# A change to a kernel

A Trainium2 kernel in raw Bass. Each change is traced through the code before it is run; then its result is given, and at the end why.

## The inputs

From the reference program:

~~~python
kernel_name = 'mk_xattn_ffn_d2_seqx_r4_72b4b3'
~~~

The reference program's inputs, by name, type and shape:

~~~text
x: float32 [8, 256, 256]
ctx_1024: float32 [8, 256, 256]
fside_Bx16xSxS2_0: float32 [8, 16, 256, 256]
mask_Bx1xSxS2_ik1: int32 [8, 1, 256, 256]
L0_xattn_W: float32 [256, 256]
L0_xattn_b: float32 [256]
L0_ffn_weight: float32 [256, 256]
L1_xattn_Wq: float32 [256, 256]
L1_xattn_Wk: float32 [256, 256]
L1_xattn_Wv: float32 [256, 256]
L1_xattn_Wo: float32 [256, 256]
L1_xattn_W1: float32 [1024, 256]
L1_xattn_b1: float32 [1024]
L1_xattn_W2: float32 [256, 1024]
L1_xattn_b2: float32 [256]
L1_xattn_g1: float32 [256]
L1_xattn_be1: float32 [256]
L1_xattn_g2: float32 [256]
L1_xattn_be2: float32 [256]
L1_ffn_Wr: float32 [256, 8]
L1_ffn_W1: float32 [8, 256, 1024]
L1_ffn_b1: float32 [8, 1024]
L1_ffn_W2: float32 [8, 1024, 256]
L1_ffn_b2: float32 [8, 256]
~~~

## The kernel

This version passes the check below. Parts that the changes do not touch are left out, as marked.

~~~python
from contextlib import ExitStack
import numpy as np
import concourse.bass as bass
from concourse import mybir
ALU = mybir.AluOpType
ACT = mybir.ActivationFunctionType
AX_X = mybir.AxisListType.X
F32 = mybir.dt.float32
F32R = mybir.dt.float32r
BF16 = mybir.dt.bfloat16
FP16 = mybir.dt.float16
I32 = mybir.dt.int32
U32 = mybir.dt.uint32
P = 128
NB, SEQ, D = 8, 256, 256
H, DK = 16, 16
QT = SEQ // P
DC = D // P
FF = 1024
FC = FF // P
NTILE = NB * QT
E = 8
CAP = max(4, -(-NB * SEQ * 2 // E))
ST = CAP // P
PAIRS = H // 2
UNITS = QT * PAIRS
# ... lines 27 to 35 left out
GROUP, SLOTS = 4, 4
A, C = "A", "C"
SEGMENTS = ("A0", "A1", "A2", "C0", "A3", "C1", "A4", "C2", "A5", "C3", "A6", "C4", "A7", "C5", "C6", "C7")
PLACE = {(name[0], int(name[1])): g for g, name in enumerate(SEGMENTS)}
ALL_UNITS = len(SEGMENTS) * UNITS
LAST_SLOT = ALL_UNITS + 2 * UNITS
def slots_of(b):
    a, c = PLACE[A, b] * UNITS, PLACE[C, b] * UNITS
    early, late = a - UNITS, c - UNITS
    at = dict(
# ... lines 46 to 52 stand in the diff
        oc=c + 21, wo=(c + 22, c + 23), y=c + 23, ln_f_apply=c + 24, z=c + 26, yb=c + 25,
        f1=tuple(c + 16 + n for n in (12, 13, 14, 15, 16, 17, 18, 19)),
        f1_copy=tuple(c + 16 + n for n in (13, 15, 17, 19)), gelu=c + 37,
        f2=tuple(c + 32 + n for n in (7, 8, 11, 12, 13, 14, 15, 16)),
        y_ffn=c + 48, ln_g=c + 49, g_scale=c + 50, x3=c + 51, ln_r=c + 53, ln_r_apply=c + 56,
        xr=c + 58, logit=c + 59, logit_copy=c + 59,
    )
    if b == 0:
# ... lines 61 to 69 stand in the diff
    end = ALL_UNITS
    if b == 5:
        at.update(f2=tuple(c + 32 + n for n in (7, 7, 8, 8, 9, 9, 10, 10)), y_ffn=c + 42, ln_g=c + 42, g_scale=c + 43,
                  x3=c + 44, ln_r=c + 45, ln_r_apply=c + 46, xr=end, logit=end + 1, logit_copy=end + 1)
    if b == 6:
        at.update(f1=tuple(end - n for n in (5, 5, 4, 4, 3, 3, 2, 2)), f1_copy=(end - 4, end - 3, end - 2, end - 1),
                  gelu=end + 1, f2=tuple(end + n for n in (3, 5, 5, 6, 6, 6, 8, 8)), y_ffn=end + 9, ln_g=end + 9,
                  g_scale=end + 10, x3=end + 11, ln_r=end + 12, ln_r_apply=end + 13, xr=end + 16, logit=end + 17,
                  logit_copy=end + 16)
    if b == 7:
        at.update(oc=end + 2, wo=(end + 4, end + 4), y=end + 4, ln_f_apply=end + 5, yb=end + 6, z=end + 7,
# ... lines 81 to 84 left out
AT = [slots_of(b) for b in range(NB)]
def wait(eng, sem, value):
    if not (isinstance(value, int) and value <= 0):
        eng.wait_ge(sem, value)
def build(nc, a, out):
    with ExitStack() as ctx:
# ... lines 91 to 96 left out
        normed_dram = nc.dram_tensor("normed_dram", [NB * SEQ, D], F32).ap()
        parts_dram = nc.dram_tensor("parts_dram", [2, 2, P, DC, SEQ], F32).ap()
# ... lines 99 to 131 left out
        ctxT = {k: lay(f"ctxT_{k}", [P, DC, SEQ]) for k in (A, C)}
        v_raw = {k: lay(f"v_raw_{k}", [P, QT, D]) for k in (A, C)}
# ... lines 134 to 137 left out
        part_h, part_l = lay("part_h", [P, DC, SEQ], F32R), lay("part_l", [P, DC, SEQ], F32R)
        q_stack, k_stack = {}, {}
        q_stack[0] = lay("q_stack_0", [P, 2, 4, DC, SEQ], F32R)
        k_stack[0] = lay("k_stack_0", [P, 4, DC, SEQ], F32R)
        q_stack[1] = lay("q_stack_1", [P, 2, 4, DC, SEQ], F32R)
# ... lines 143 to 150 left out
        nrmT = lay("nrmT", [P, DC, SEQ])
# ... lines 152 to 164 left out
        w_v = lay("w_v", [P, DC, D])
# ... lines 166 to 179 left out
        k_stack[1] = lay("k_stack_1", [P, 4, DC, SEQ], F32R)
# ... lines 181 to 224 left out
        ps_m = [psum(f"ps_m{i}") for i in range(2)]
        ld = {n: sem(f"ld_{n}") for n in ("x0", "x1", "x", "w_b", "rows", "w", "const", "ctxT_A", "ctxT_C", "v_A", "mask",
                                          "bias0", "bias1", "bias2", "bias3", "k_stack", "q_stack", "w1e", "w2e", "b2e", "moe_const")}
# ... lines 228 to 244 left out
        sems = {n: sem(n) for n in (
            "part_h", "part_l", "out_h", "out_l", "q_zero_0", "q_zero_1",
            "warm_set", "x_biased", "qa_T", "mask_ready", "va_step", "va_ready",
            "oa_T", "oa_T_copied", "wa_out", "x1_ready",
            "hb_T", "hb_T_copied", "had_out", "q_step", "q_int_ready", "q_int_T", "q_int_T_copied",
            "tern_out", "yq_ready", "x2_ready",
            "k_out", "v_out", "v_copied", "vc_step", "vc_ready",
# ... lines 252 to 262 left out
        S = sems
# ... lines 264 to 275 left out
        def pe_tokens(bank, actT, weight, t):
            for c in range(DC):
                ins = nc.tensor.matmul(bank[:, t * D:(t + 1) * D], actT[:, c, t * P:(t + 1) * P],
                                       weight[:, c, :], start=(c == 0), stop=(c == DC - 1))
            return ins
        def pe_features(bank, actT, weight, o):
            for c in range(DC):
                ins = nc.tensor.matmul(bank[:, o * SEQ:(o + 1) * SEQ], weight[:, c, o * P:(o + 1) * P],
                                       actT[:, c, :], start=(c == 0), stop=(c == DC - 1))
            return ins
        def flat(tile):
            return tile[:, :, :].rearrange("p c q -> p (c q)")
        def mask_of(b):
# ... lines 289 to 294 stand in the diff
            return 2 * PLACE[kind, b] + "kq".index(which)
        def unit_heads(u):
            return [u % PAIRS * 2, u % PAIRS * 2 + 1]
        def segment(U):
            g, u = divmod(U, UNITS)
            return SEGMENTS[g][0], int(SEGMENTS[g][1]), g, u
        def pe_scores(pe, U):
            kind, b, g, u = segment(U)
            qt = u // PAIRS
            if u == 0:
                pe.wait_ge(ld["k_stack"], (g + 1) * (16 * K_LOADS))
                pe.wait_ge(ld["q_stack"], (g + 1) * (16 * Q_LOADS))
            wait(pe, neg_ready, U - 1)
            for i, h in enumerate(unit_heads(u)):
                c, j = divmod(h // 2, 4)
                ins = nc.tensor.matmul(ps_s[U % 2][:, i * SEQ:(i + 1) * SEQ],
                                       q_stack[g % 2][:, h % 2, j, c, qt * P:(qt + 1) * P],
                                       k_stack[g % 2][:, j, c, :], start=True, stop=True)
# ... lines 313 to 322 left out
        def pe_values(pe, U):
            kind, b, g, u = segment(U)
# ... lines 325 to 327 left out
            if u == 0:
                pe.wait_ge(S["va_ready"] if kind == A else S["vc_ready"], b + 1)
            if u % 4 == 0:
                wait(pe, o_copied, U // 4 - 1)
            for i, h in enumerate(unit_heads(u)):
                col = h % 8 * VW
                n = 0
                for kb in range(QT):
                    for part in (p_hi, p_lo):
                        ins = nc.tensor.matmul(ps_o[half][:, col:col + VW],
                                               part[:, U % 4, (i * QT + kb) * P:(i * QT + kb + 1) * P],
# ... lines 339 to 342 left out
        def pe_prepare_a(pe, t, b):
            if t == AT[b]["q_a"]:
# ... lines 345 to 347 left out
                if b > 0:
                    pe.wait_ge(S["part_l"], part_number(A, b, "k"))
                if b == 3:
                    pe.wait_ge(S["v_copied"], 1)
# ... lines 352 to 354 left out
        def pe_rest(pe, t, b):
            at = AT[b]
            if t == at["oa"]:
                wait(pe, o_ready, PLACE[A, b] * 4 + 4)
# ... lines 359 to 361 left out
                if b == 1:
                    pe.wait_ge(S["part_l"], part_number(C, 0, "k") + 1)
# ... lines 364 to 367 left out
                if b == 7:
                    pe.wait_ge(S["part_l"], part_number(C, 6, "k") + 1)
                pe_transposes(ps_m[0], attn, ident, S["oa_T"])
            for n in range(2):
                if t == at["wa"][n]:
                    if n == 0:
                        pe.wait_ge(S["oa_T_copied"], b + 1)
                    ins = pe_tokens(ps_m[0], attnT, w_a, n)
                    if n == 1:
# ... lines 377 to 382 stand in the diff
                    if n == 0:
                        pe.wait_ge(S["hb_T_copied"], b + 1)
                    ins = pe_tokens(ps_m[0], nrmT, had, n)
                    if n == 1:
                        ins.then_inc(S["had_out"], 1)
            if t == at["qi"]:
                pe.wait_ge(S["q_int_ready"], b + 1)
                for c in range(DC):
                    for n in range(QT):
# ... lines 392 to 394 left out
            if t == at["tern"]:
                pe.wait_ge(S["q_int_T_copied"], b + 1)
                pe_tokens(ps_m[0], q_intT, w_b_ternT, 0)
                pe_tokens(ps_m[0], q_intT, w_b_ternT, 1).then_inc(S["tern_out"], 1)
        def pe_prepare_c(pe, t, b):
            at = AT[b]
            for n in range(2):
                if t == at["k"][n]:
                    if n == 0:
                        pe.wait_ge(ld["ctxT_C"], b * 16 + 16)
# ... lines 405 to 410 left out
                    ins = pe_features(ps_m[0], ctxT[C], w_k, n)
                    if n == 1:
                        ins.then_inc(S["k_out"], 1)
            if t == at["xc"]:
                pe.wait_ge(ln_done["C"], b + 1)
                if b < 2:
                    pe.wait_ge(S["part_l"], part_number(A, b + 2, "q") + 1)
# ... lines 418 to 420 left out
                    pe.wait_ge(S["yf_ready"], b - 1 if b < 6 else 5)
                pe_transposes(ps_m[1], norm_c(b), ident, S["xc_T"])
            for n in range(2):
                if t == at["q"][n]:
                    if n == 0:
                        pe.wait_ge(S["xc_T_copied"], b + 1)
                    ins = pe_features(ps_m[1], nrmT_c, w_q, n)
                    if n == 1:
                        ins.then_inc(S["q_out"], 1)
# ... lines 430 to 437 stand in the diff
            at = AT[b]
            if t == at["oc"]:
                wait(pe, o_ready, PLACE[C, b] * 4 + 4)
                if b == 5:
                    pe.wait_ge(S["part_l"], part_number(C, 7, "k") + 1)
                if b < 5:
                    pe.wait_ge(S["part_l"], part_number(C, b + 1, "k") + 1)
                if b > 5:
                    pe.wait_ge(S["f1_copied"], 4 * b - 1)
                pe_transposes(ps_m[0], attn, ident, S["oc_T"])
            for n in range(2):
                if t == at["wo"][n]:
                    if n == 0:
                        pe.wait_ge(S["oc_T_copied"], b + 1)
                    ins = pe_tokens(ps_m[0], attnT, w_o, n)
                    if n == 1:
                        ins.then_inc(S["wo_out"], 1)
            if t == at["z"]:
                pe.wait_ge(ln_done["F"], b + 1)
                pe_transposes(ps_m[0], nrm["F"], ident, S["z_T"])
            for hc in range(FC if b < NB - 1 else 0):
                if t == at["f1"][hc]:
                    if hc == 0:
# ... lines 461 to 467 stand in the diff
                            pe.wait_ge(S["yf_ready"], b)
                    if hc == 4:
                        pe.wait_ge(S["f1_copied"], 4 * b + 1)
                    if hc == 6:
                        pe.wait_ge(S["f1_copied"], 4 * b + 2)
                    for c in range(DC):
                        ins = nc.tensor.matmul(ps_m[hc // 2 % 2][:, (hc % 2) * SEQ:(hc % 2 + 1) * SEQ],
                                               w_1[:, c, hc * P:(hc + 1) * P], nrmT[:, c, :],
                                               start=(c == 0), stop=(c == DC - 1))
                    if hc % 2 == 1:
                        ins.then_inc(S["f1_out"], 1)
            for n in range(FC if b < NB - 1 else 0):
                if t == at["f2"][n]:
                    if n == 0:
                        pe.wait_ge(S["gelu_done"], b + 1)
                        if b < 4:
                            pe.wait_ge(S["part_l"], part_number(A, b + 4, "q") + 1)
                        if b == 4:
                            pe.wait_ge(S["v_copied"], 7)
                        if b > 5:
                            pe.wait_ge(S["logit_ready"], b)
                    tile, quarter = divmod(n, 4)
                    for hc in (2 * quarter, 2 * quarter + 1):
                        ins = nc.tensor.matmul(ps_m[1][:, tile * D:(tile + 1) * D], hidT[:, hc, tile * P:(tile + 1) * P],
                                               w_2[:, hc, :], start=(hc == 0), stop=(hc == FC - 1))
                    if n == FC - 1:
                        ins.then_inc(S["f2_out"], 1)
            if b == NB - 1:
# ... lines 496 to 503 stand in the diff
                    pe.wait_ge(S["yf_ready"], 7)
                if b == 7:
                    pe.wait_ge(S["logit_ready"], 7)
                pe_transposes(ps_m[1], nrm["R"], ident, S["xr_T"])
            if t == at["logit"]:
                pe.wait_ge(S["xr_T_copied"], b + 1)
                for n in range(QT):
                    for c in range(DC):
                        ins = nc.tensor.matmul(ps_m[1][:, n * E:(n + 1) * E], nrmT_c[:, c, n * P:(n + 1) * P],
# ... lines 513 to 515 left out
        def pe_last_ffn(pe, t):
            b = NB - 1
# ... lines 518 to 542 left out
        def pe_layers(pe):
            for t in range(-UNITS, LAST_SLOT):
                if t == 0:
                    pe_scores(pe, 0)
                    pe_scores(pe, 1)
                if 0 <= t < ALL_UNITS:
                    if t + 2 < ALL_UNITS:
                        pe_scores(pe, t + 2)
                    pe_prob_transposes(pe, t)
                if LAG <= t < ALL_UNITS + LAG:
                    pe_values(pe, t - LAG)
                pe_start(pe, t)
                for b in range(NB):
                    pe_prepare_a(pe, t, b)
                    pe_rest(pe, t, b)
                    pe_prepare_c(pe, t, b)
                    pe_finish(pe, t, b)
        def ve_ln_stats(ve, k, b, src):
            for t in range(QT):
                ins = nc.vector.bn_stats(st6[k][:, t, :], src(t))
            ins.then_inc(ln_bn[k], 1)
            ve.wait_ge(ln_bn[k], b + 1)
            for t in range(QT):
                ins = nc.vector.bn_aggr(mv[k][:, t, :], st6[k][:, t, :])
            ins.then_inc(ln_stats[k], 1)
        nrm_used = {"A": S["qa_T"], "B": S["hb_T"], "C": S["xc_T"], "F": S["z_T"], "G": S["x3_ready"], "R": S["xr_T"]}
        def ve_ln_apply(ve, k, b, src, dst=None):
            dst = nrm[k] if dst is None else dst
            ve.wait_ge(ln_rstd[k], b + 1)
# ... lines 572 to 582 left out
        def ve_neg_scores(ve, U):
            kind, b, g, u = segment(U)
            qt = u // PAIRS
            slot, round_ = u // 2 % SLOTS, u // 2 // SLOTS
            if u == 0 and kind == A:
                ve.wait_ge(S["mask_ready"], b + 1)
            if u % 2 == 0 and kind == C:
# ... lines 590 to 592 left out
            for i, h in enumerate(unit_heads(u)):
                add = mask_of(b)[:, qt, :] if kind == A else bias_t[:, slot, h % GROUP, :]
# ... lines 595 to 602 left out
        def ve_part_low(ve, n, src, scale):
            wait(ve, S["out_l"], n * 16)
            ve.wait_ge(S["part_h"], n + 1)
            nc.vector.scalar_tensor_tensor(flat(part_l), src, scale, flat(part_h).bitcast(F32),
                                           ALU.mult, ALU.subtract).then_inc(S["part_l"], 1)
        def ve_prepare_a(ve, t, b):
# ... lines 609 to 611 left out
                ve_ln_stats(ve, "A", b, xtile(b))
            if t == at["k_a"] and b == 0:
                ve.wait_ge(S["part_h"], 1)
                nc.vector.tensor_tensor(part_l[:, :, :], ctxT[A][:, :, :], part_h[:, :, :].bitcast(F32),
                                        ALU.subtract).then_inc(S["part_l"], 1)
            if t == at["ln_a_apply"]:
                ve_ln_apply(ve, "A", b, xtile(b))
            if t == at["q_a_low"]:
                ve_part_low(ve, part_number(A, b, "q"), ps_m[1][:, :], DK ** -0.5)
        def ve_rest(ve, t, b):
            at = AT[b]
            if t == at["x1"]:
                ve.wait_ge(S["x_biased"], b + 1)
                ve.wait_ge(S["wa_out"], b + 1)
                nc.vector.tensor_tensor(xpair(b), tokens(ps_m[0]), xpair(b), ALU.add).then_inc(S["x1_ready"], 1)
                ve.wait_ge(S["x1_ready"], b + 1)
                ve_ln_stats(ve, "B", b, xtile(b))
            if t == at["ln_b_apply"]:
                ve_ln_apply(ve, "B", b, xtile(b))
            if t == at["quant"][0]:
                step = b * 4
                ve.wait_ge(S["had_out"], b + 1)
                nc.vector.tensor_reduce(q_amax[:, :], tokens(ps_m[0]), AX_X,
                                        ALU.max, apply_absolute_value=True).then_inc(S["q_step"], 1)
                ve.wait_ge(S["q_step"], step + 1)
                nc.vector.tensor_scalar(q_scale[:, :], q_amax[:, :], 1e-5, 1.0 / 7.0,
# ... lines 638 to 650 stand in the diff
                ve.wait_ge(S["q_capped"], b + 1)
                wait(ve, S["q_int_T"], b)
                nc.vector.tensor_scalar(q_int[:, :, :], q_rnd[:, :, :], -8.0, None,
                                        ALU.max).then_inc(S["q_int_ready"], 1)
            if t == at["yq"]:
                ve.wait_ge(S["tern_out"], b + 1)
                for n in range(QT):
                    ins = nc.vector.scalar_tensor_tensor(y_quant[:, n, :], ps_m[0][:, n * D:(n + 1) * D],
                                                         q_scale[:, n:n + 1], w_b_row[:, :], ALU.mult, ALU.mult)
                ins.then_inc(S["yq_ready"], 1)
        def ve_prepare_c(ve, t, b):
            at = AT[b]
            if t == at["ln_c"]:
                ve.wait_ge(S["x2_ready"], b + 1)
                ve_ln_stats(ve, "C", b, xtile(b))
            if t == at["ln_c_apply"]:
                if b == NB - 1:
                    ve.wait_ge(S["qa_T"], NB)
                else:
                    wait(ve, S["xq_kept"], b)
                ve_ln_apply(ve, "C", b, xtile(b), norm_c(b))
            if t == at["k_low"]:
                ve_part_low(ve, part_number(C, b, "k"), ps_m[0][:, :], 1.0)
            if t == at["q_low"]:
                ve_part_low(ve, part_number(C, b, "q"), ps_m[1][:, :], DK ** -0.5)
        def ve_finish(ve, t, b):
# ... lines 677 to 685 left out
            if t == at["y_ffn"]:
                ve.wait_ge(S["yb_ready"], b + 1)
                ve.wait_ge(S["f2_out"], b + 1)
                if b < NB - 1:
# ... lines 690 to 698 left out
            if t == at["g_scale"] and b < NB - 1:
                ve_ln_apply(ve, "G", b, lambda n: y_of(b)[:, n, :])
            if t == at["g_scale"] and b == NB - 1:
# ... lines 702 to 731 left out
        def ve_layers(ve):
            for t in range(-UNITS, LAST_SLOT):
# ... lines 734 to 744 left out
                for b in range(NB):
# ... lines 746 to 748 left out
                for b in range(NB):
# ... lines 750 to 761 left out
        def ac_part_high(ac, n, src, scale):
            wait(ac, S["part_l"], n)
            wait(ac, S["out_h"], n * 16)
            nc.scalar.activation(flat(part_h), src, ACT.Copy, scale=scale).then_inc(S["part_h"], 1)
        def ac_prepare_a(ac, t, b):
            at = AT[b]
            if t == at["k_a"]:
                ac.wait_ge(ld["ctxT_A"], b * 16 + 16)
                ac_part_high(ac, part_number(A, b, "k"), flat(ctxT[A]), 1.0)
            if t == at["q_a"]:
                ac.wait_ge(S["qa_T"], b + 1)
                ac_part_high(ac, part_number(A, b, "q"), ps_m[1][:, :], DK ** -0.5)
        def ac_rest(ac, t, b):
            at = AT[b]
            if t == at["oa"]:
                ac.wait_ge(S["oa_T"], b + 1)
                nc.scalar.copy(flat(attnT), ps_m[0][:, :]).then_inc(S["oa_T_copied"], 1)
            if t == at["hb"]:
                ac.wait_ge(S["hb_T"], b + 1)
                nc.scalar.copy(flat(nrmT), ps_m[0][:, :]).then_inc(S["hb_T_copied"], 1)
            if t == at["qi"]:
                ac.wait_ge(S["q_int_T"], b + 1)
                nc.scalar.copy(flat(q_intT), ps_m[0][:, 0:256].bitcast(BF16)).then_inc(S["q_int_T_copied"], 1)
        def ac_prepare_c(ac, t, b):
            at = AT[b]
            if t == at["k_high"]:
                ac.wait_ge(S["k_out"], b + 1)
                ac_part_high(ac, part_number(C, b, "k"), ps_m[0][:, :], 1.0)
            if t == at["xc"]:
                ac.wait_ge(S["xc_T"], b + 1)
                nc.scalar.copy(flat(nrmT_c), ps_m[1][:, :]).then_inc(S["xc_T_copied"], 1)
            if t == at["q_high"]:
                ac.wait_ge(S["q_out"], b + 1)
                ac_part_high(ac, part_number(C, b, "q"), ps_m[1][:, :], DK ** -0.5)
# ... lines 796 to 802 stand in the diff
                ac.wait_ge(S["oc_T"], b + 1)
                nc.scalar.copy(flat(attnT), ps_m[0][:, :]).then_inc(S["oc_T_copied"], 1)
            if t == at["z"]:
                ac.wait_ge(S["z_T"], b + 1)
                for c in range(DC):
                    ins = nc.scalar.activation(nrmT[:, c, :], ps_m[0][:, c * SEQ:(c + 1) * SEQ], ACT.Identity,
                                               bias=cols[:, DC + c:DC + c + 1], scale=cols[:, c:c + 1])
                ins.then_inc(S["z_T_copied"], 1)
            for n in range(FC // 2 if b < NB - 1 else 0):
# ... lines 812 to 825 left out
            for n in range(FC // 2 if b == NB - 1 else 0):
# ... lines 827 to 834 left out
            if t == at["xr"]:
                ac.wait_ge(S["xr_T"], b + 1)
                nc.scalar.copy(flat(nrmT_c), ps_m[1][:, :]).then_inc(S["xr_T_copied"], 1)
        def ac_o_copy(ac, half):
# ... lines 839 to 841 left out
            nc.scalar.copy(o_raw[:, i, :, :].rearrange("p h v -> p (h v)"), ps_o[i][:, 0:8 * VW]).then_inc(o_copied, 1)
        def ac_layers(ac):
            for t in range(-UNITS, LAST_SLOT):
                if t == ALL_UNITS:
                    nc.scalar.activation(warm[:, 1:2], warm[:, 0:1], ACT.Gelu)
                if t == 0:
                    ac_exp(ac, 0)
                if 0 <= t < ALL_UNITS:
                    if t + 1 < ALL_UNITS:
                        ac_exp(ac, t + 1)
                    ac_high_part(ac, t)
                if half_at(t) is not None:
                    ac_o_copy(ac, half_at(t))
# ... lines 855 to 860 stand in the diff
        def po_rstd(po, k, b):
            po.wait_ge(ln_stats[k], b + 1)
            nc.gpsimd.tensor_scalar(var_eps[k][:, :], mv[k][:, :, 1], EPS, None, ALU.add).then_inc(ln_eps[k], 1)
            po.wait_ge(ln_eps[k], b + 1)
            nc.gpsimd.tensor_tensor(rstd[k][:, :], var_eps[k][:, :], half_neg[:, :], ALU.pow).then_inc(ln_rstd[k], 1)
        def po_split_values(po, k, b, n, step_sem, ready_sem):
            raw = v_raw[k][:, :, :].rearrange("p t (h d) -> p t h d", h=H)
            rest = v_rest[:, :, :].rearrange("p t (h d) -> p t h d", h=H)
            part = [v_parts[PLACE[k, b] % 2][:, :, :, i * DK:(i + 1) * DK] for i in range(3)]
            if n > 0:
                po.wait_ge(step_sem, 4 * b + n)
            for t in range(QT):
                if n == 0:
                    ins = nc.gpsimd.tensor_copy(part[0][:, t], raw[:, t])
                if n == 1:
                    ins = nc.gpsimd.tensor_tensor(rest[:, t], raw[:, t], part[0][:, t], ALU.subtract)
                if n == 2:
                    ins = nc.gpsimd.tensor_copy(part[1][:, t], rest[:, t])
                if n == 3:
                    ins = nc.gpsimd.tensor_tensor(raw[:, t], rest[:, t], part[1][:, t], ALU.subtract)
                if n == 4:
                    ins = nc.gpsimd.tensor_copy(part[2][:, t], raw[:, t])
            ins.then_inc(step_sem if n < 4 else ready_sem, 1)
        def po_prepare_a(po, t, b):
# ... lines 885 to 887 left out
            if t == at["k_a"] and b > 0:
                n = part_number(A, b, "k")
                wait(po, S["out_l"], n * 16)
                po.wait_ge(S["part_h"], n + 1)
                nc.gpsimd.tensor_tensor(part_l[:, :, :], ctxT[A][:, :, :], part_h[:, :, :].bitcast(F32),
                                        ALU.subtract).then_inc(S["part_l"], 1)
# ... lines 894 to 898 left out
            if t == at["mask"]:
                po.wait_ge(ld["mask"], b * 16 + 16)
                wait(po, neg_ready, 0 if b < 2 else PLACE[A, 0 if b == 2 else b - 1] * UNITS + UNITS)
                nc.gpsimd.tensor_scalar(mask_of(b)[:, :, :], mask_int[:, :, :], 0, MASKED,
                                        ALU.is_equal, ALU.mult).then_inc(S["mask_ready"], 1)
            for n in range(5):
                if t == at["va"] + n:
                    if n == 0:
                        po.wait_ge(ld["v_A"], b * 16 + 16)
                        wait(po, pv_done, max(PLACE[A, b] - 1, 0) * UNITS)
                    po_split_values(po, A, b, n, S["va_step"], S["va_ready"])
        def po_rest(po, t, b):
# ... lines 911 to 913 left out
            if t == at["x2"]:
                po.wait_ge(S["yq_ready"], b + 1)
                nc.gpsimd.tensor_tensor(xpair(b), xpair(b), y_quant[:, :, :], ALU.add).then_inc(S["x2_ready"], 1)
        def po_prepare_c(po, t, b):
            at = AT[b]
            if t == at["ln_c"]:
                po_rstd(po, "C", b)
            if t == at["xq"]:
                po.wait_ge(ln_done["C"], b + 1)
                wait(po, S["y_ready"], b)
                nc.gpsimd.tensor_copy(xq_res[:, :, :], norm_c(b)[:, :, :]).then_inc(S["xq_kept"], 1)
            for n in range(5):
                if t == at["vc"] + n:
                    if n == 0:
                        po.wait_ge(S["v_copied"], b + 1)
                        po.wait_ge(pv_done, (PLACE[C, b] - 1) * UNITS)
                    po_split_values(po, C, b, n, S["vc_step"], S["vc_ready"])
        def po_finish(po, t, b):
# ... lines 932 to 940 left out
            if t == at["ln_g"] - 1 and b == NB - 1:
                nc.gpsimd.tensor_tensor(xpair(b), xpair(b), rows[:, 3:4, :].to_broadcast([P, QT, D]),
                                        ALU.add).then_inc(S["g_added"], 1)
            if t == at["g_scale"] and b < NB - 1:
# ... lines 945 to 950 left out
            if t == at["x3"] and b < NB - 1:
# ... lines 952 to 955 left out
        def po_o_normalise(po, half):
# ... lines 957 to 966 left out
            if j == 0 and g > 0:
                before = SEGMENTS[g - 1]
                po.wait_ge(S["oa_T"] if before[0] == A else S["oc_T"], int(before[1]) + 1)
            dst = attn[:, qt, i * P:(i + 1) * P].rearrange("p (h d) -> p h d", h=8)
            nc.gpsimd.tensor_tensor(dst, o_sum[:, i, :, :], o_inv[:, i, :, :].to_broadcast([P, 8, DK]),
                                    ALU.mult).then_inc(o_ready, 1)
        def po_layers(po):
            for t in range(-UNITS, LAST_SLOT):
                if half_at(t) is not None:
                    po_o_normalise(po, half_at(t))
                if t == 0:
                    po_zero_stack(po)
                for b in range(NB):
                    po_prepare_a(po, t, b)
                    po_rest(po, t, b)
                    po_prepare_c(po, t, b)
                    po_finish(po, t, b)
        def ve_start(ve, s):
            done = [(0, 4, 8)[s] if s < 3 else None]
            def step(ins):
                ins.then_inc(S["wb_step"], 1)
                done[0] += 1
                ve.wait_ge(S["wb_step"], done[0])
            if s == 0:
                ve.wait_ge(ld["const"], 16 * N_CONST)
                nc.vector.tensor_copy(ident_b[:, :], ident[:, :])
                ve.wait_ge(ld["w_b"], 16)
                step(nc.vector.tensor_reduce(w_b_abs[:, :], w_b[:, :, :], AX_X, ALU.add, apply_absolute_value=True))
                step(nc.vector.tensor_scalar(w_b_scale[:, :], w_b_abs[:, :], 1.0 / D, 1e-5, ALU.mult, ALU.max))
                step(nc.vector.tensor_scalar(w_b_half[:, :, 0], w_b_scale[:, :], 0.5, None, ALU.mult))
                step(nc.vector.tensor_scalar(w_b_half[:, :, 1], w_b_scale[:, :], -0.5, None, ALU.mult))
            if s == 1:
                for c in range(DC):
                    step(nc.vector.tensor_scalar(w_b_pos[:, c, :], w_b[:, c, :], w_b_half[:, c, 0:1], None, ALU.is_gt))
                    step(nc.vector.tensor_scalar(w_b_negv[:, c, :], w_b[:, c, :], w_b_half[:, c, 1:2], None, ALU.is_lt))
            if s == 2:
                for c in range(DC):
                    step(nc.vector.tensor_copy(w_b_bc[:, c, :], w_b_scale[:, c:c + 1].to_broadcast([P, P])))
                step(nc.vector.tensor_tensor(w_b_tern[:, :, :], w_b_pos[:, :, :], w_b_negv[:, :, :], ALU.subtract))
        N_START = 11
        def pe_start(pe, s):
# ... lines 1008 to 1010 left out
            wait(pe, S["part_l"], 2)
# ... lines 1012 to 1016 left out
        def ac_start(ac, s):
# ... lines 1018 to 1020 left out
            nc.scalar.copy(w_b_ternT[:, :, :].rearrange("p c q -> p (c q)"), ps_m[0][:, :]).then_inc(S["wb_copied"], 1)
            nc.scalar.copy(w_b_row[:, :], ps_m[1][:, 0:D]).then_inc(S["wb_copied"], 1)
        def po_start(po):
            nc.gpsimd.memset(q_stack[0][:, :, :, :, :].bitcast(F32), 0.0).then_inc(S["q_zero_0"], 1)
# ... lines 1025 to 1030 left out
        def po_zero_stack(po):
            nc.gpsimd.memset(q_stack[1][:, :, :, :, :].bitcast(F32), 0.0).then_inc(S["q_zero_1"], 1)
# ... lines 1033 to 1041 left out
        def ve_route(ve):
            done = [0]
            def step(ins):
# ... lines 1045 to 1048 left out
            ve.wait_ge(S["logit_ready"], NB)
            step(nc.vector.tensor_reduce(rt_max[:, :, :], logits[:, :, :], AX_X, ALU.max))
            step(nc.vector.tensor_tensor(rt_shift[:, :, :], logits[:, :, :], every_expert(rt_max), ALU.subtract))
            ve.wait_ge(S["rt_exp"], 1)
            step(nc.vector.tensor_reduce(rt_sum[:, :, :], rt_exp[:, :, :], AX_X, ALU.add))
            step(nc.vector.reciprocal(rt_inv[:, :, :], rt_sum[:, :, :]))
            step(nc.vector.tensor_tensor(score[:, :, :], rt_exp[:, :, :], every_expert(rt_inv), ALU.mult))
            nc.vector.memset(cur[:, :, :], 0.0)
            step(nc.vector.tensor_copy(ones_b[:, :], moe_f32[:, 0:P]))
        def ve_info(ve, n):
# ... lines 1059 to 1063 left out
            if n == 2:
                part = moe_f32[:, 3 * P + ST + 1 + NTILE:].rearrange("p (t o) -> p t o", o=1)
                nc.vector.tensor_copy(info[:, :, :, 1], part.to_broadcast([P, NTILE, E]))
# ... lines 1067 to 1130 left out
        def ve_slots(ve):
            n0 = 4 * ROUNDS
            done = [n0]
            def step(ins):
# ... lines 1135 to 1137 left out
            step(nc.vector.tensor_tensor(above[:, :, :], score[:, :, :], every_tile(cur), ALU.is_gt))
            step(nc.vector.tensor_tensor(equal[:, :, :], score[:, :, :], every_tile(cur), ALU.is_equal))
            ve.wait_ge(S["sel_out"], 2)
            step(nc.vector.tensor_reduce(count[:, :], ps_m[0][:, 0:P].rearrange("p (t e) -> p e t", t=NTILE),
                                         AX_X, ALU.add))
            step(nc.vector.tensor_scalar(room[:, 0, :], count[:, :], -1.0, float(CAP), ALU.mult, ALU.add))
            step(nc.vector.tensor_tensor(early[:, :, :], ps_m[1][:, 0:P].rearrange("p (t e) -> p t e", e=E),
                                         every_tile(room), ALU.is_lt))
            step(nc.vector.tensor_tensor(tied[:, :, :], early[:, :, :], equal[:, :, :], ALU.mult))
            step(nc.vector.tensor_tensor(chosen[:, :, :], tied[:, :, :], above[:, :, :], ALU.add))
            ve.wait_ge(S["slot_out"], 1)
            step(nc.vector.scalar_tensor_tensor(slot_1[:, :, :].rearrange("p t e -> p (t e)"), ps_m[1][:, 0:P], 1.0,
                                                tok(chosen), ALU.add, ALU.mult))
            step(nc.vector.tensor_scalar(slot[:, :, :], slot_1[:, :, :], -1.0, None, ALU.add))
            firsts = moe_f32[:, 3 * P:3 * P + ST + 1].rearrange("p (o s) -> p o s", o=1)
            step(nc.vector.tensor_tensor(slot_ge[:, :, :, :].rearrange("p t e s -> p (t e) s"),
# ... lines 1154 to 1159 left out
            step(nc.vector.tensor_reduce(tok(block_no), slot_ge[:, :, :, 1:ST].rearrange("p t e s -> p (t e) s"),
# ... lines 1161 to 1279 left out
        def ac_split_tokens(ac, e):
            ac.wait_ge(S["xg_T"], e + 1)
            for c in range(DC):
                ins = nc.scalar.copy(xT_h[:, c, :], ps_m[c][:, :])
            ins.then_inc(S["xT_hi"], 1)
        def ac_high_w1(ac, e, parts):
            for n in parts:
                half = slice((n % 2) * 512, (n % 2 + 1) * 512)
                nc.scalar.copy(w1_h[:, n // 2, half], w1e[:, n // 2, half]).then_inc(S["w1_hi"], 1)
        def ac_high_w2(ac, e, n):
            nc.scalar.copy(w2_h[:, 2 * n:2 * n + 2, :], w2e[:, 2 * n:2 * n + 2, :]).then_inc(S["w2_hi"], 1)
# ... lines 1291 to 1349 left out
        def _(sp):
            def load_a(b):
                if b > 0:
                    sp.wait_ge(S["part_l"], part_number(A, b - 1, "k") + 1)
                sp.dma_start(ctxT[A][:, :, :], a["ctxT"][b]).then_inc(ld["ctxT_A"], 16)
            def load_mask(b):
                wait(sp, S["mask_ready"], b)
                sp.dma_start(mask_int[:, :, :], a["mask"][b]).then_inc(ld["mask"], 16)
            def load_va(b):
                wait(sp, S["va_ready"], b)
# ... lines 1360 to 1365 stand in the diff
                if round_ == 1:
                    sp.wait_ge(neg_ready, PLACE[C, b] * UNITS + 2 * slot + 2)
                elif b > 0:
                    sp.wait_ge(neg_ready, PLACE[C, b - 1] * UNITS + UNITS // 2 + 2 * slot + 2)
# ... lines 1370 to 1385 stand in the diff
                    sp.wait_ge(S["wb_copied"], 2)
                wait(sp, scores_ready, max(g - 1, 0) * UNITS)
            def k_in(kind, b, blocks=(0, 1, 2, 3)):
                n, buffer = part_number(kind, b, "k"), PLACE[kind, b] % 2
                stack_free(kind, b)
                for i in blocks:
                    if i % 2 == 0:
                        sp.wait_ge(S["out_h" if i == 0 else "out_l"], n * 16 + 16)
                    sp.dma_start(k_stack[buffer][2 * DK * i:2 * DK * (i + 1), :, :, :].bitcast(F32),
                                 parts_dram[0, i // 2].rearrange("(j r) c q -> r j c q", j=4)).then_inc(ld["k_stack"], 16)
            def q_in(kind, b):
                n, buffer = part_number(kind, b, "q"), PLACE[kind, b] % 2
                sp.wait_ge(S[f"q_zero_{buffer}"], 1)
                stack_free(kind, b)
                for i in (0, 2, 1, 3):
                    if i < 2:
                        sp.wait_ge(S["out_h" if i == 0 else "out_l"], n * 16 + 16)
                    for par in range(2):
                        first = 2 * DK * i + DK * par
                        sp.dma_start(q_stack[buffer][first:first + DK, par, :, :, :].bitcast(F32),
                                     parts_dram[1, i % 2].rearrange("(j r) c q -> r j c q", j=4)[DK * par:DK * (par + 1)]
                                     ).then_inc(ld["q_stack"], 16)
            def store_x(f):
                sp.wait_ge(S["x3_ready"], f + 1)
                sp.dma_start(out.rearrange("(b t p) d -> b p t d", p=P, t=QT)[f], xpair(f)).then_inc(S["stored_x"], 16)
            def store_normed(f):
                sp.wait_ge(ln_done["R"], f + 1)
# ... lines 1413 to 1425 stand in the diff
                if t == max(at["va"] + 5, 0) and b + 1 < NB:
# ... lines 1427 to 1439 stand in the diff
                for slot in range(SLOTS):
                    if b > 0 and t == PLACE[C, b - 1] * UNITS + UNITS // 2 + 2 * slot:
                        load_bias(b, slot)
                    if t == first + 2 * slot:
                        load_bias(b, SLOTS + slot)
            def stores(t, b):
                at = AT[b]
                if t == at["x3"] + 1:
                    store_x(b)
                if t == at["ln_r_apply"] + 1:
                    store_normed(b)
            def slot(t):
                for b in range(NB):
# ... lines 1453 to 1460 left out
            parts_out(A, 0, "k")
            k_in(A, 0, (0, 1))
            parts_out(A, 0, "q")
# ... lines 1464 to 1472 left out
            for dst, src in ((w_a, "w_a"), (had, "had"), (w_k, "w_k"), (w_v, "w_v"), (w_q, "w_q")):
                sp.dma_start(dst[:, :, :], a[src]).then_inc(ld["w"], 16)
            load_c(0)
            for t in range(0, UNITS):
                slot(t)
                if t == 8:
                    sp.dma_start(x_all[:, 2 * QT:NTILE, :].rearrange("p (b t) d -> p b t d", t=QT),
                                 a["x"][2:NB].rearrange("b p t d -> p b t d")).then_inc(ld["x"], 16)
# ... lines 1481 to 1486 left out
            for t in range(UNITS, LAST_SLOT):
                slot(t)
            sp.wait_ge(S["logit_ready"], NB)
# ... lines 1490 to 1500 left out
            sp.wait_ge(S["stored_x"], 16 * NB)
            sp.wait_ge(S["stored_n"], 16 * NB)
# ... lines 1503 to 1538 left out
        def _(po):
            po_start(po)
            po_layers(po)
            po.wait_ge(S["stored_x"], 16 * NB)
            po.wait_ge(S["stored_n"], 16 * NB)
# ... lines 1544 to 1547 left out
K_LOADS, Q_LOADS = 4, 8
def kernel(**inputs):
# ... lines 1550 to 1552 left out
    part = np.arange(P)
    arrays = {
        "x": i["x"],
        "ctx": i["ctx_1024"],
        "ctxT": i["ctx_1024"].transpose(0, 2, 1),
# ... lines 1558 to 1562 left out
        "w_q": i["L1_xattn_Wq"].T, "w_k": i["L1_xattn_Wk"].T, "w_v": i["L1_xattn_Wv"].T, "w_o": i["L1_xattn_Wo"].T,
# ... lines 1564 to 1573 left out
        "moe_f32": np.concatenate([np.ones((P, P)), np.triu(np.ones((P, P)), 1),
                                   np.broadcast_to(np.arange(P), (P, P)), np.broadcast_to(np.arange(ST + 1) * P, (P, ST + 1)),
                                   np.broadcast_to(np.arange(NTILE), (P, NTILE)), part[:, None]], 1).astype(np.float32),
# ... lines 1577 to 1579 left out
    a = {k: nc.dram_tensor(f"in_{k}", v.shape, mybir.dt.from_np(v.dtype), kind="ExternalInput").ap() for k, v in arrays.items()}
    out = nc.dram_tensor("out", [NB * SEQ, D], F32, kind="ExternalOutput").ap()
# ... lines 1582 to 1585 left out
    a["ctxT"] = a["ctxT"].rearrange("b (c p) s -> b p c s", p=P)
    a["bias"] = a["bias"].rearrange("b h (t p) k -> b p t h k", p=P)
    for k in ("w_a", "had", "w_b", "w_q", "w_k", "w_v", "w_o", "w_1", "w_2", "w_r"):
# ... lines 1589 to 1593 left out
    return r.results[0]["out"].reshape(NB, SEQ, D)
# ... lines 1595 to 1599 left out
~~~

## The check

Each version is built for the chip and then run in the instruction-level simulator with its race detector on. The run must end, and the outputs must be finite and agree with the reference within bounds. A version can fail by a data race, a semaphore race, a deadlock, NaN or inf, wrong values, a read of memory that it has not written, or a refusal by the build. The simulator fills memory that was never written with NaN and refuses most reads of bytes that still belong to an earlier tile.

## Change 1, to the kernel above

~~~diff
--- before.py
+++ after.py
@@ -46,7 +46,7 @@
         ln_a=early + 1 if b < 3 else early - 4, ln_a_apply=early + 2 if b < 3 else early - 3,
         k_a=early, x_biased=early + 3, q_a=early + 5, q_a_low=early + 6, mask=early + 5, va=early + 7,
         oa=a + 19, wa=(a + 20, a + 21), x1=a + 21, ln_b_apply=a + 22, hb=a + 24, had=(a + 25, a + 26),
-        quant=(a + 26, a + 27), qi=a + 29, tern=a + 30, yq=a + 30, x2=a + 31,
+        quant=(a + 26, a + 26, a + 27), qi=a + 29, tern=a + 30, yq=a + 30, x2=a + 31,
         k=(late + 1, late + 2), k_high=late + 2, k_low=late + 3, ln_c=late, ln_c_apply=late + 1, xc=late + 3,
         q=(late + 4, late + 5), q_high=late + 5, q_low=late + 6, v=(late + 8, late + 9), v_copy=late + 9, vc=late + 10,
         xq=late + 8 if b == 0 else PLACE[C, b - 1] * UNITS + 24,
@@ -61,9 +61,12 @@
         at.update(ln_a=early, ln_a_apply=early + 1, x_biased=early + 15, mask=early + 3, va=early + 4)
     if b in (1, 7):
         at.update(oa=a + 20, wa=(a + 21, a + 22), x1=a + 22, ln_b_apply=a + 23, hb=a + 25, had=(a + 26, a + 27),
-                  quant=(a + 27, a + 28), qi=a + 30, tern=a + 31, yq=a + 31, x2=a + 32)
+                  quant=(a + 27, a + 27, a + 28), qi=a + 30, tern=a + 31, yq=a + 31, x2=a + 32)
     if b == 4:
         at.update(f2=tuple(c + 32 + n for n in (11, 12, 12, 13, 13, 14, 15, 16)))
+    if 0 < b < 6:
+        before = PLACE[C, b - 1] * UNITS
+        at.update(v=(before + 6, before + 6), v_copy=before + 7, vc=late + 2)
     if b == 6:
         at.update(k=(late + 2, late + 2), k_high=late + 2, k_low=late + 3, xc=late + 5, q=(late + 6, late + 6),
                   q_high=late + 6, q_low=late + 7, v=(late + 8, late + 8), v_copy=late + 8, vc=late + 9)
@@ -289,6 +292,8 @@
             return nrm["C"] if b == 1 else mask_add
         def y_of(b):
             return mask_add if b == 6 else y_attn
+        def v_bank(b):
+            return ps_m[0] if 0 < b < 6 else ps_m[1]
         def norm_c(b):
             return nrm["A"] if b == NB - 1 else nrm["C"]
         def part_number(kind, b, which):
@@ -377,6 +382,8 @@
                         ins.then_inc(S["wa_out"], 1)
             if t == at["hb"]:
                 pe.wait_ge(ln_done["B"], b + 1)
+                if 1 < b < 7:
+                    pe.wait_ge(S["v_copied"], b)
                 pe_transposes(ps_m[0], nrm["B"], ident, S["hb_T"])
             for n in range(2):
                 if t == at["had"][n]:
@@ -430,8 +437,12 @@
             for n in range(2):
                 if t == at["v"][n]:
                     if n == 0:
-                        pe.wait_ge(S["part_l"], part_number(C, b, "q") + 1)
-                    ins = pe_tokens(ps_m[1], ctxT[C], w_v, n)
+                        pe.wait_ge(ld["ctxT_C"], b * 16 + 16)
+                        if 0 < b < 6:
+                            pe.wait_ge(S["x1_ready"], b + 2)
+                        else:
+                            pe.wait_ge(S["part_l"], part_number(C, b, "q") + 1)
+                    ins = pe_tokens(v_bank(b), ctxT[C], w_v, n)
                     if n == 1:
                         ins.then_inc(S["v_out"], 1)
         def pe_finish(pe, t, b):
@@ -461,7 +472,7 @@
                         pe.wait_ge(S["z_T_copied"], b + 1)
                     if hc == 2:
                         if b == 0:
-                            pe.wait_ge(S["v_copied"], 2)
+                            pe.wait_ge(S["part_l"], part_number(C, 1, "q") + 1)
                         elif b < 6:
                             pe.wait_ge(S["logit_ready"], b)
                         else:
@@ -496,8 +507,10 @@
                 pe_last_ffn(pe, t)
             if t == at["xr"]:
                 pe.wait_ge(ln_done["R"], b + 1)
-                if b < 5:
-                    pe.wait_ge(S["v_copied"], b + 3 if b < 4 else 8)
+                if b < 4:
+                    pe.wait_ge(S["part_l"], part_number(C, b + 2, "q") + 1)
+                if b == 4:
+                    pe.wait_ge(S["v_copied"], 8)
                 if b == 5:
                     pe.wait_ge(S["f1_copied"], 4 * 7)
                 if b == 6:
@@ -638,13 +651,14 @@
                                         ALU.max, ALU.mult).then_inc(S["q_step"], 1)
                 ve.wait_ge(S["q_step"], step + 2)
                 nc.vector.reciprocal(q_inv[:, :], q_scale[:, :]).then_inc(S["q_step"], 1)
-                ve.wait_ge(S["q_step"], step + 3)
+            if t == at["quant"][1]:
+                ve.wait_ge(S["q_step"], b * 4 + 3)
                 wait(ve, S["x2_ready"], b)
                 for n in range(QT):
                     ins = nc.vector.tensor_scalar(q_rnd[:, n, :], ps_m[0][:, n * D:(n + 1) * D], q_inv[:, n:n + 1],
                                                   ROUND, ALU.mult, ALU.add)
                 ins.then_inc(S["q_step"], 1)
-            if t == at["quant"][1]:
+            if t == at["quant"][2]:
                 ve.wait_ge(S["q_step"], b * 4 + 4)
                 nc.vector.tensor_scalar(q_rnd[:, :, :], q_rnd[:, :, :], -ROUND, 7.0,
                                         ALU.add, ALU.min).then_inc(S["q_capped"], 1)
@@ -796,7 +810,7 @@
             if t == at["v_copy"]:
                 ac.wait_ge(S["v_out"], b + 1)
                 wait(ac, S["vc_ready"], b)
-                nc.scalar.copy(flat(v_raw[C]), ps_m[1][:, :]).then_inc(S["v_copied"], 1)
+                nc.scalar.copy(flat(v_raw[C]), v_bank(b)[:, :]).then_inc(S["v_copied"], 1)
         def ac_finish(ac, t, b):
             at = AT[b]
             if t == at["oc"]:
@@ -855,6 +869,7 @@
                 ac_start(ac, t)
                 for b in range(NB):
                     ac_prepare_a(ac, t, b)
+                for b in range(NB):
                     ac_rest(ac, t, b)
                     ac_prepare_c(ac, t, b)
                     ac_finish(ac, t, b)
@@ -1360,6 +1375,7 @@
                 sp.dma_start(v_raw[A][:, :, :], a["ctx"][b]).then_inc(ld["v_A"], 16)
             def load_c(b):
                 wait(sp, S["v_out"], b)
+                wait(sp, S["k_out"], b)
                 sp.dma_start(ctxT[C][:, :, :], a["ctxT"][b]).then_inc(ld["ctxT_C"], 16)
             def load_bias(b, group):
                 slot, round_ = group % SLOTS, group // SLOTS
@@ -1370,16 +1386,18 @@
                 qt, quad = divmod(group, H // GROUP)
                 sp.dma_start(bias_t[:, slot, :, :], a["bias"][b][:, qt, quad * GROUP:(quad + 1) * GROUP]
                              ).then_inc(ld[f"bias{slot}"], 16)
-            def parts_out(kind, b, which):
+            def parts_out(kind, b, which, part="hl"):
                 n, g = part_number(kind, b, which), PLACE[kind, b]
-                if which == "k":
-                    wait(sp, ld["k_stack"], g * (16 * K_LOADS))
-                else:
-                    wait(sp, ld["q_stack"], g * (16 * Q_LOADS))
-                sp.wait_ge(S["part_h"], n + 1)
-                sp.dma_start(parts_dram["kq".index(which), 0], part_h[:, :, :].bitcast(F32)).then_inc(S["out_h"], 16)
-                sp.wait_ge(S["part_l"], n + 1)
-                sp.dma_start(parts_dram["kq".index(which), 1], part_l[:, :, :].bitcast(F32)).then_inc(S["out_l"], 16)
+                if "h" in part:
+                    if which == "k":
+                        wait(sp, ld["k_stack"], g * (16 * K_LOADS))
+                    else:
+                        wait(sp, ld["q_stack"], g * (16 * Q_LOADS))
+                    sp.wait_ge(S["part_h"], n + 1)
+                    sp.dma_start(parts_dram["kq".index(which), 0], part_h[:, :, :].bitcast(F32)).then_inc(S["out_h"], 16)
+                if "l" in part:
+                    sp.wait_ge(S["part_l"], n + 1)
+                    sp.dma_start(parts_dram["kq".index(which), 1], part_l[:, :, :].bitcast(F32)).then_inc(S["out_l"], 16)
             def stack_free(kind, b):
                 g = PLACE[kind, b]
                 if g == 1:
@@ -1413,13 +1431,17 @@
                 sp.dma_start(normed_dram.rearrange("(b t p) d -> b p t d", p=P, t=QT)[f], nrm["R"][:, :, :]).then_inc(S["stored_n"], 16)
             def prepare_a(t, b):
                 at = AT[b]
+                if b > 0 and t == at["k_a"]:
+                    parts_out(A, b, "k", "h")
                 if b > 0 and t == at["k_a"] + 1:
-                    parts_out(A, b, "k")
+                    parts_out(A, b, "k", "l")
                     k_in(A, b)
                     if b + 1 < NB:
                         load_a(b + 1)
-                if b > 0 and t == at["q_a"] + 2:
-                    parts_out(A, b, "q")
+                if b > 0 and t == at["q_a"]:
+                    parts_out(A, b, "q", "h")
+                if b > 0 and t == at["q_a_low"] + 1:
+                    parts_out(A, b, "q", "l")
                     q_in(A, b)
                 if t == max(at["mask"] + 2, 0) and b + 1 < NB:
                     load_mask(b + 1)
@@ -1427,13 +1449,17 @@
                     load_va(b + 1)
             def prepare_c(t, b):
                 at = AT[b]
+                if t == at["k_high"]:
+                    parts_out(C, b, "k", "h")
                 if t == at["k_low"] + 1:
-                    parts_out(C, b, "k")
+                    parts_out(C, b, "k", "l")
                     k_in(C, b)
+                if t == at["q_high"]:
+                    parts_out(C, b, "q", "h")
                 if t == at["q_low"] + 1:
-                    parts_out(C, b, "q")
+                    parts_out(C, b, "q", "l")
                     q_in(C, b)
-                if t == at["v"][1] + 1 and b + 1 < NB:
+                if t == max(at["k"][1], at["v"][1]) + 1 and b + 1 < NB:
                     load_c(b + 1)
             def biases(t, b):
                 first = PLACE[C, b] * UNITS
~~~

### Trace

1. The diff, hunk by hunk.
 - `quant` becomes a triple, in the default and for b in (1, 7).
 - For 0 < b < 6, `v`, `v_copy` and `vc` move earlier.
 - `v_bank(b)` picks `ps_m[0]` for 0 < b < 6, else `ps_m[1]`.
 - `hb` gains a wait on `v_copied`.
 - V's matmuls wait on `ld["ctxT_C"]`, then on `x1_ready` or `part_l`.
 - `f1` hc 2 (b = 0) and `xr` (b < 4) swap `v_copied` for `part_l`.
 - The quant step is split over three `if`s.
 - `v_copy` reads `v_bank(b)`.
 - ACT runs all `ac_prepare_a` calls before the rest.
 - `load_c` also waits on `k_out` and is placed after both K and V.
 - `parts_out` splits into "h" and "l", with "h" issued earlier on SP.

2. Slots of the moved V. C0..C5 sit at places 3, 5, 7, 9, 11, 13.
 - b=1: before=48, v=54, v_copy=55, late=64, vc=66..70, k=65,66.
 - b=3: before=112, v=118, v_copy=119, vc=130..134.
 - b=5: before=176, v=182, v_copy=183, vc=194..198.
 - The A segment just before place before/16 is A(b+1): A2 at 32, A4 at 96, A6 at 160. Its `x1` is at a+21 = 53, 117, 181 and its `hb` at 56, 120, 184. V therefore falls between the read of `wa` and the write of `hb`.

3. Does V overwrite something live in `ps_m[0]`? For b=1 PE waits `S["x1_ready"], b + 2` = 3, which A2's `tensor_tensor` on `tokens(ps_m[0])` increments. That read is the last of the bank after `wa`. The others nearby, at b=3: C1's z at 106, f1 hc 0,1 at 108,109, copied at 109, f1 hc 4,5 at 112,113, copied at 113, then A4's oa at 115. All precede `wa` at 116,117. C2's oc is at 133. Nothing else touches the bank in 118..120.

4. Does `hb` overwrite V before ACT has copied it? `if 1 < b < 7: pe.wait_ge(S["v_copied"], b)`: A2 waits for 2, the count after C1's copy; A6 waits for 6, after C5's. A bank conflict between ACT's copy and PE or VE is closed by the same wait, since VE next reads the bank only after `had_out`. A7 needs none, because C6 uses `ps_m[1]`.

5. Is ctxT there for the early V, and is it kept for the later K? `load_c(b + 1)` goes out at max(k[1], v[1]) + 1: for b=0 at 42, before V at 54; for b=1 at 67, before 86; for b=4 at 163 (late=160, k[1]=162), before 182. PE waits `ld["ctxT_C"]` ≥ b*16+16 at V. The reload waits for `v_out` ≥ b and `k_out` ≥ b, so both readers are done. `v_out` alone would no longer cover K; with `k_out`, the order holds. One load at a time is in flight on this semaphore.

6. `v_raw[C]` and the Pool split. ACT waits `vc_ready` ≥ b: for b=2 at slot 87, C1's split ran at 66..70. Pool's first step waits `v_copied` ≥ b+1 and `pv_done` ≥ (PLACE-1)*16. The second protects `v_parts[PLACE % 2]`, last used by place-2. For b=1 that is 64 units.

7. Can Pool at late+2 now stall PE for ever? Unit late-1 is finished at PE slot late-1+LAG, possibly after late+2. LAG's value is left out. PE needs from Pool only earlier work there: `xc` at late+3 uses Pool's `ln_c` of slot late. For b=3, C1's `xr` is at 138 and its `ln_r` at 133, while Pool stands at 130. The score path printed for Pool has only normalisation of past halves. No cycle is shown. `v_rest` is shared by A and C splits, but C1's split fills 66..70 and A4's 87..91.

8. Which waits went away with V leaving `ps_m[1]`? The bank's last reader is now `q_low`, which waits `part_h` first, so `part_l` covers ACT too.
 - `f1` hc 2 of C0, slot 78: waits for C1's q `part_l`, made at 70.
 - `xr` of C0, slot 106: C2's q_low at 102. `xr` of C3, slot 202: C5's q_low at 198.
 - `f1` hc 2 of C1, slot 110: `logit_ready` ≥ 1, after that `xr`.
 - A4's q_a: `part_l` ≥ part_number(A,4,"k") includes C1's q.
 - C0, C6 and C7 keep `ps_m[1]`: A3's q_a waits `v_copied` 1, C4's f2 waits 7, and C4's `xr` waits 8.

9. ACT's reordered loop. Can `q_a` now wait for a PE transpose which itself waits for an ACT copy moved behind it? A3's q_a is at 53; PE's earlier work there is A2's `wa[1]`, whose `oa_T_copied` came from slot 51. A4's q_a at 85 meets C0's `gelu` (offset 37), which PE's q_a does not need. Places two before any A are A segments, so no `oc` coincides. At `k_a`, ACT waits only for `part_l`, `out_h` and the load. The order of `part_h` numbers stays ascending.

10. SP's split. "h" is issued at `k_a`, `q_a`, `k_high` or `q_high`, "l" later, always h before l for one n, so the `ld` wait before h also guards l's DRAM half.
 - Two DMAs in flight on `out_h`? For C: k h at late+2, `k_in` at late+4 waits n*16+16, q h at late+5. For A: h at early, `k_in` at early+1, q h at early+5. C6: late+2, late+4, late+6. Each completes before the next, as the Trainium skill's DMA page asks of a shared semaphore.
 - Can SP hang on `part_h`? For A1 at slot 0 it waits for 3; ACT at slot 0 needs `ctxT_A` 32. The place of `load_a(1)` is left out; no printed line shows it behind this wait. In the middle, A4's `part_h` needs a load issued at A3's slot 49. Bias groups are requested about eight units ahead, so SP's shorter lead starves nobody.

11. Quant: entries 0 and 1 share a slot and run in sequence on VE, with `q_step` ≥ 4b+3 still waited before `q_inv` is read, and entry 2 keeps the old second slot. Counts are unchanged, four per b.

12. Forecast: every moved access met a wait that covers it. The riskiest is V into `ps_m[0]` between x1 and hb, closed by `pe.wait_ge(S["x1_ready"], b + 2)` before and `pe.wait_ge(S["v_copied"], b)` after. The remaining doubt is a stall around left-out lines (LAG, SP's prologue), which nothing printed turns into a fault. A pass is expected.

Verdict before the run: it passes the check (chance of passing: 83 in 100).

### Result

The version passed the check.

## Why change 1 passed

A near version failed with a data race:

~~~text
RaceCondition: Single-core race (core 0)
WRITE(nrmT) without proper synchronization with prior op READ(nrmT) which is PE instruction #1321, but this WRITE is only synchronized with PE instructions through #1320.
Prior Instruction I-2631 :  PE Matmult out=[dt.float32@ps_m1_set+256:[[512, 128], [1, 256]]] in=[dt.float32@nrmT_set:[[512, 128], [1, 256]], dt.float32@w_1_set+896:[[2048, 128], [1, 128]]] start_tensor_calc=True stop_tensor_calc=False tile_size=(128, 128) tile_position=(0, 0) 
Current Instruction I-12608 : ACT TensorCopy wait:S[oa_T]>=4 out=[dt.float32@nrmT_set:[[512, 128], [1, 512]]] in=[dt.float32@ps_m0_set:[[512, 128], [1, 512]]]  update:S[oa_T_copied]++1
~~~

From that version to this one:

~~~diff
--- before.py
+++ after.py
@@ -568,8 +568,6 @@
                 for b in range(NB):
                     pe_prepare_a(pe, t, b)
-                for b in range(NB):
                     pe_rest(pe, t, b)
                     pe_prepare_c(pe, t, b)
-                for b in range(NB):
                     pe_finish(pe, t, b)
         def ve_ln_stats(ve, k, b, src):
@@ -875,5 +873,4 @@
                     ac_rest(ac, t, b)
                     ac_prepare_c(ac, t, b)
-                for b in range(NB):
                     ac_finish(ac, t, b)
         def po_rstd(po, k, b):
@@ -997,8 +994,6 @@
                 for b in range(NB):
                     po_prepare_a(po, t, b)
-                for b in range(NB):
                     po_rest(po, t, b)
                     po_prepare_c(po, t, b)
-                for b in range(NB):
                     po_finish(po, t, b)
         def ve_start(ve, s):
~~~

The change reorders ACT within a slot: every `ac_prepare_a` call now runs first, but `ac_rest`, `ac_prepare_c` and `ac_finish` stay together per batch. PE's loop, which the change leaves alone, keeps all four calls of a batch together, and that is enough at slot 83, where C0's last `f1` entry (48+16+19) and A3's `oa` (64+19) fall together.

Here PE runs `pe_finish(pe, t, b)` for b=0 before `pe_rest` for b=3. The hc 7 matmuls on `nrmT` thus precede the transposes that raise `S["oa_T"]`, and `ac.wait_ge(S["oa_T"], b + 1)` covers them.

The near version put `for b in range(NB):` before `pe_rest`, `pe_finish` and `ac_finish`, and likewise in Pool's loop; the PE lines and the one before `ac_finish` together make this race. PE then issued A3's transposes first and C0's hc 7 afterwards. Its message fits: the prior read uses `w_1_set+896` (7*128) into `ps_m1_set+256`, PE instruction #1321; the write waits `S[oa_T]>=4`, which covers PE through #1320 only.

The printed copy writes `attnT`, yet the message names `nrmT`; the declaration of `attnT` is left out, but the update of `S[oa_T_copied]` marks the write as that copy, so the two share bytes. The deciding rule comes from code and message: a semaphore wait covers only PE work up to the instruction that increments it. The moved V copies rest on `x1_ready` before and `v_copied` after. Neither version's chip behaviour was run.

The trace in hindsight. The forecast was right. Steps 3, 4 and 8 decided it: the recounted slots and waits for V in `ps_m[0]` and for the emptied `ps_m[1]` hold. Step 10 is false in "Bias groups are requested about eight units ahead": the first four groups of C1 to C5 are requested 24 units ahead (C1: 56 for 80); eight holds for the second four and for C6 and C7. Step 9 tested the ACT loop for a stall and for the order of the `part_h` numbers, never the shared slot 83 with its `nrmT` read and `oa` copy, which the near version broke. Steps 7 and 10 rested on left-out LAG and SP prologue lines; the passing run settles those stall doubts for the simulator.

To carry over. When a change regroups per-batch calls inside a slot loop, list the batches whose calls share a slot and check that each buffer's last read still precedes the instruction whose increment releases the next write.
